# A change to a kernel

A Trainium2 kernel in raw Bass. Each change is traced through the code before it is run; then its result is given, and at the end why.

## The inputs

From the reference program:

~~~python
kernel_name = 'mk_adj_preln_d2_adj_r2_3fe8db'
~~~

The reference program's inputs, by name, type and shape:

~~~text
x: float32 [4096, 128]
adj: float32 [4096, 4096]
L0_gnn_W_msg: float32 [128, 128]
L0_gnn_b_msg: float32 [128]
L0_gnn_W_ih: float32 [384, 128]
L0_gnn_W_hh: float32 [384, 128]
L0_gnn_b_ih: float32 [384]
L0_gnn_b_hh: float32 [384]
L1_gnn_beta: float32 [1]
~~~

## The kernel

This version passes the check below. Parts that the changes do not touch are left out, as marked.

~~~python
import concourse.bass as bass
from concourse import mybir
from contextlib import ExitStack
def gnn_gru_then_masked_attention(
    nc: bass.Bass,
    x: bass.AP,
    adj: bass.AP,
    W_msg: bass.AP,
    b_msg: bass.AP,
    W_ih: bass.AP,
    W_hh: bass.AP,
    b_ih: bass.AP,
    b_hh: bass.AP,
    beta: bass.AP,
    out: bass.AP,
):
    f32, f16, i32 = mybir.dt.float32, mybir.dt.float16, mybir.dt.int32
    ALU = mybir.AluOpType
    ACT = mybir.ActivationFunctionType
    AX = mybir.AxisListType
    N, D = x.shape
    P = 128
    QD = 32
    G = 16
    NT = N // P
    R = 4
    CH = R * P
    NC = N // CH
    PIECE = 512
    NP = N // PIECE
    KB = PIECE // P
    NK = N // P
    SLOTS = 4
    NPAIR = NK // 2
    NGRP = 4
    NWHOLE, NTURN, NSPLIT = 2, 2, 4
    AHEAD = 3
    NB = 4
    W = 2 * D + 1
    LN_EPS = 1e-5
    NEG = 1e9
    H_SCALE = 2.0 ** 8
    A_SCALE = 2.0 ** 10
    Q_SCALE = 2.0 ** 8
    L_SCALE = Q_SCALE * Q_SCALE
    P_LOG_SCALE = 6.931471805599453
    adj_v = adj.rearrange("(c r p) k -> p c r k", p=P, r=R)
    adj_q = adj.rearrange("(c g r) (b a m) -> c b a r g m", r=QD, g=G, a=4, m=P)
    x_v = x.rearrange("(b p j) d -> p b (j d)", p=P, j=R)
    out_v = out.rearrange("(b p j) d -> p b j d", p=P, j=R)
    def tile_cols(ap, j):
        return ap.rearrange("p (i j) -> p j i", j=R)[:, j, :]
    ctx = ExitStack()
    with ctx:
        def sb(name, shape, dt):
            return ctx.enter_context(nc.sbuf_tensor(name, shape, dt))
        def sem(name):
            return ctx.enter_context(nc.semaphore(name))
        ring = sb("adj_ring", [P, SLOTS, R, PIECE], f32)
        xs = sb("xs", [P, NT, D], f32)
# ... lines 61 to 67 left out
        q_hi = sb("q_hi", [P, N], f16)
        q_lo = sb("q_lo", [P, N], f16)
        k_hi = sb("k_hi", [P, N], f16)
        k_lo = sb("k_lo", [P, N], f16)
        vals = sb("vals", [P, NT, W + 1], f16)
        w_nat = sb("w_nat", [P, 7, D], f32)
        wT = sb("wT", [P, 7, D], f32)
        ident = sb("ident", [P, P], f32)
# ... lines 76 to 82 left out
        p_bias = sb("p_bias", [P, 1], f32)
# ... lines 84 to 91 left out
        m_row = sb("m_row", [P, NT], f32)
        h_st = sb("h_st", [P, R, D], f32)
        hT = sb("hT", [P, CH], f32)
        aggT = sb("aggT", [P, CH], f32)
        msgT = sb("msgT", [P, CH], f32)
        rT = sb("rT", [P, CH], f32)
        zT = sb("zT", [P, CH], f32)
        tT = sb("tT", [P, CH], f32)
        nT = sb("nT", [P, CH], f32)
        dT = sb("dT", [P, CH], f32)
        x1_st = sb("x1_st", [P, R, D], f32)
        z1 = sb("z1", [P, R, D], f32)
        h1s = sb("h1s", [P, R, D], f32)
        h1n = sb("h1n", [P, R, D], f32)
        neg_mean = sb("neg_mean", [P, NT], f32)
        h_scale = sb("h_scale", [P, R], f32)
        mxo = sb("mxo", [P, NC * G], f32)
        sq = sb("sq", [P, R, D], f32)
        n2 = sb("n2", [P, R], f32)
        va2 = sb("va2", [P, 2 * R], f32)
        rs2 = sb("rs2", [P, 2 * R], f32)
        c1 = sb("c1", [P, 2 * R], f32)
        c2 = sb("c2", [P, 2 * R], f32)
        p_hi = sb("p_hi", [P, NB, CH], f16)
        p_lo = sb("p_lo", [P, NB, CH], f16)
        m_quad = sb("m_quad", [P, NC, G], f32)
        m_now = sb("m_now", [P, G], f32)
        minus_one = sb("minus_one", [P, 1], f32)
        idle = sb("idle", [P, NP + 1], f32)
        sums = sb("sums", [P, R, W], f32)
        o_den = sb("o_den", [P, R], f32)
        o_t, o_st = x1_st, h_st
        masks = h0[:, :, :].rearrange("p (s r q) d -> p s r (q d)", s=2, r=R)
        ring_q = [ring[:, s, :, :].rearrange("p r n -> p (r n)").rearrange("p (g m) -> p g m", g=G)
                  for s in range(SLOTS)]
        turned_mask = turned[:, :, :, :].rearrange("p a b n -> p (a b) n")
        ps = ctx.enter_context(nc.psum_tensor("ps", [P, 8, 512], f32))
        tile2 = [ps[:, 2 * b:2 * b + 2, :].rearrange("p a n -> p (a n)") for b in range(2)]
        AGG, G5, G6, G7 = (ps[:, b, :] for b in (4, 5, 6, 7))
        accs = [ps[:, 4 + r, :] for r in range(R)]
        s_x = [sem(f"x_loaded{g}") for g in range(2)]
        s_w = sem("weights_loaded")
        s_b = sem("biases_loaded")
        s_ring = [sem(f"ring_loaded{s}") for s in range(SLOTS)]
        s_ring1 = [sem(f"ring_loaded_again{s}") for s in range(SLOTS)]
        s_ident0 = sem("ident_zeroed")
        s_ident = sem("ident_ready")
# ... lines 139 to 183 left out
        s_vh = sem("vals_hi_ready")
        s_qkl = sem("qk_lo_ready")
        s_vl = sem("vals_lo_ready")
        s_m = sem("row_max_ready")
        s_ma = sem("mask_taken")
        s_mk = sem("mask_ready")
        s_mq = sem("odd_mask_ready")
        s_tm = sem("mask_tile_turned")
        s_am = sem("mask_added")
        s_s = sem("logits_ready")
        s_p = sem("probs_ready")
        s_pl = sem("probs_lo_ready")
        s_pv = sem("probs_used")
        s_accd = sem("acc_evacuated_by_dve")
        s_acca = sem("acc_evacuated_by_act")
        s_den = sem("denominators_inverted")
        s_o = sem("output_staged")
        s_out = sem("out_stored")
        def even(p):
            return p % 4 < 2
        def n_of(p):
            return p // 4 * 2 + p % 2
        ODD = [p for p in range(NPAIR) if not even(p)]
        GATE = 14
        def nth(c, p):
            return NPAIR // 2 * c + n_of(p)
        def tile_of(n):
            return n // 8 * 2 + n % 2, n % 8 // 2, n % 2 == 1
        block = ctx.enter_context(nc.Block())
        @block.sync
        def _(sp):
            def load(c, pc, waits, layer):
                for semaphore, value in waits:
                    sp.wait_ge(semaphore, value)
                slot = pc % SLOTS
                if pc % 2:
                    for a in range(4):
                        sp.dma_start(ring_q[slot][QD * a:QD * (a + 1), :, :],
                                     adj_q[c, pc, a, :, :, :]).then_inc((s_ring1 if layer else s_ring)[slot], 16)
                else:
                    sp.dma_start(ring[:, slot, :, :], adj_v[:, c, :, pc * PIECE:(pc + 1) * PIECE])\
                      .then_inc((s_ring1 if layer else s_ring)[slot], 16)
            def free0(c, pc):
                return [(s_mxd, NP * c + pc + 1)]
            def free1(c, pc):
                return [(s_tm if pc % 2 else s_ma, NK // 2 * c + KB * (pc // 2 + 1))]
            def before(c, pc, free):
                return free(c - 1, pc + NP - SLOTS) if pc < SLOTS else free(c, pc - SLOTS)
            for pc in range(NP):
                load(0, pc, before(0, pc, free0) if pc >= SLOTS else [], 0)
            with sp.Fori(1, NC) as c:
                for pc in range(NP):
                    load(c, pc, before(c, pc, free0), 0)
            for pc in range(NP):
                load(0, pc, before(0, pc, free1) if pc >= SLOTS else free0(NC - 1, pc + NP - SLOTS), 1)
            def store(c):
                sp.wait_ge(s_o, c + 1)
                sp.dma_start(out_v[:, c, :, :], o_st[:, :, :]).then_inc(s_out, 16)
            with sp.Fori(1, NC) as c:
                for pc in range(NP):
                    if pc == 6:
                        store(c - 1)
                    load(c, pc, before(c, pc, free1), 1)
            store(NC - 1)
            sp.wait_ge(s_out, 16 * NC)
        @block.gpsimd
        def _(pool):
            seq = [0]
            def link(ins):
                seq[0] += 1
                ins.then_inc(pool_seq, 1)
                pool.wait_ge(pool_seq, seq[0])
            nc.gpsimd.memset(ident[:, :], 0.0).then_inc(s_ident0, 1)
            pool.wait_ge(s_ident0, 1)
            nc.gpsimd.affine_select(out=ident[:, :], in_=ident[:, :], compare_op=ALU.not_equal, fill=1.0,
                                    base=0, pattern=[[-1, P]], channel_multiplier=1).then_inc(s_ident, 1)
            nc.gpsimd.memset(minus_one[:, :], -1.0)
            nc.gpsimd.memset(vals[:, :, 2 * D:2 * D + 1], H_SCALE).then_inc(s_ones, 1)
            def lo(c, p):
                n = nth(c, p)
                b = n_of(p) % NSPLIT
                pool.wait_ge(s_hi, n + 1)
                nc.gpsimd.tensor_tensor(split_lo[:, b, :], turned[:, n_of(p) % NTURN, :, :].rearrange("p j n -> p (j n)"),
                                        split_hi[:, b, :], ALU.subtract).then_inc(s_lo, 1)
            def scale_h0(m):
                pool.wait_ge(s_z0, m + 1)
                pool.wait_ge(s_rs0, min(m, 1) + 1)
                s8 = slice(8 * m, 8 * m + 8)
                nc.gpsimd.tensor_tensor(h0[:, s8, :], h0[:, s8, :], rs[:, s8].unsqueeze(2).broadcast_to([P, 8, D]),
                                        ALU.mult).then_inc(s_h0, 1)
            def stage_h(g):
                pool.wait_ge(s_h0, NGRP)
                nc.gpsimd.tensor_copy(h_st[:, :, :], h0[:, bass.ds(g * R, R), :]).then_inc(s_hst, 1)
            def gate(g, base):
                pool.wait_ge(s_nT, g + 1)
                nc.gpsimd.tensor_tensor(dT[:, :], hT[:, :], nT[:, :], ALU.subtract).then_inc(pool_seq, 1)
                pool.wait_ge(pool_seq, base + 1)
                nc.gpsimd.tensor_tensor(dT[:, :], dT[:, :], zT[:, :], ALU.mult).then_inc(pool_seq, 1)
                pool.wait_ge(pool_seq, base + 2)
                nc.gpsimd.tensor_tensor(dT[:, :], dT[:, :], nT[:, :], ALU.add).then_inc(s_g, 1)
            def h1(g):
                pool.wait_ge(s_rs, g + 1)
                nc.gpsimd.tensor_tensor(h1s[:, :, :], z1[:, :, :], h_scale[:, :].unsqueeze(2).broadcast_to([P, R, D]),
                                        ALU.mult).then_inc(s_h1, 1)
            def vals_lo(g):
                pool.wait_ge(s_vh, g + 1)
                nc.gpsimd.tensor_tensor(vals[:, bass.ds(g * R, R), 0:D], h1s[:, :, :],
                                        vals[:, bass.ds(g * R, R), D:2 * D], ALU.subtract).then_inc(s_vl, 1)
            scale_h0(0)
            for p in ODD:
                lo(0, p)
                if p == 3:
                    for m in range(1, NGRP):
                        scale_h0(m)
            stage_h(0)
            def chunk0(c, older):
                for p in ODD:
                    if p == GATE:
                        gate(c - 1, 2 * (c - 1))
                    lo(c, p)
                    if older and p == 7:
                        h1(c - 2)
                    if older and p == 11:
                        vals_lo(c - 2)
                stage_h(c)
# ... lines 309 to 311 left out
            def hold(i):
                nc.gpsimd.tensor_tensor(idle[:, i:i + 1], ident[:, 0:1], ident[:, 0:1], ALU.mult)
            def mask(c, pc):
                slot = pc % SLOTS
                if pc == 1:
                    pool.wait_ge(s_m, c + 1)
                pool.wait_ge(s_ring1[slot], 64 * (2 * c + 1 + pc // SLOTS))
                hold(pc)
                nc.gpsimd.tensor_scalar(ring[:, slot, :, :], ring[:, slot, :, :], -1.0, NEG * L_SCALE,
                                        ALU.add, ALU.mult).then_inc(pool_mask, 1)
                pool.wait_ge(pool_mask, NP // 2 * c + pc // 2 + 1)
                nc.gpsimd.tensor_tensor(ring_q[slot], ring_q[slot], m_now[:, :].unsqueeze(2)
                                        .broadcast_to([P, G, P]), ALU.subtract).then_inc(s_mq, 1)
            def output(c, first):
                pool.wait_ge(s_den, c + 1)
                nc.gpsimd.tensor_tensor(o_t[:, :, :], sums[:, :, 0:D], sums[:, :, D:2 * D], ALU.add).then_inc(pool_out, 1)
                pool.wait_ge(pool_out, 2 * c + 1)
                nc.gpsimd.tensor_tensor(o_t[:, :, :], o_t[:, :, :], o_den[:, :].unsqueeze(2).broadcast_to([P, R, D]),
                                        ALU.mult).then_inc(pool_out, 1)
                pool.wait_ge(pool_out, 2 * c + 2)
                if not first:
                    pool.wait_ge(s_out, 16 * c)
                hold(NP)
                nc.gpsimd.tensor_tensor(o_st[:, :, :], o_t[:, :, :], xs[:, bass.ds(c * R, R), :], ALU.add).then_inc(s_o, 1)
            h1(NC - 2)
            vals_lo(NC - 2)
# ... lines 338 to 342 left out
            def chunk1(c, first):
                for pc in (1, 3, 5, 7):
                    if pc == 5:
                        output(c - 1, first)
                    mask(c, pc)
# ... lines 348 to 352 left out
        def _(act):
# ... lines 354 to 370 left out
            def h_z(m):
                act.wait_ge(s_st, min(m, 1) + 1)
                for t in range(8 * m, 8 * m + 8):
                    last = nc.scalar.activation(h0[:, t, :], xs[:, t, :], ACT.Relu, bias=neg_mean[:, t:t + 1])
                last.then_inc(s_z0, 1)
            def h_hi(m):
                act.wait_ge(s_h0, m + 1)
                nc.scalar.activation(h0_hi[:, 4 * m:4 * m + 4, :], h0[:, 8 * m + 4:8 * m + 8, :], ACT.Copy,
                                     scale=H_SCALE).then_inc(s_h0hi, 1)
# ... lines 380 to 397 left out
            def take_agg(g):
                act.wait_ge(s_agg, NPAIR * (g + 1))
                nc.scalar.activation(aggT[:, :], AGG, ACT.Copy, scale=1.0 / (H_SCALE * A_SCALE)).then_inc(s_aggT, 1)
            def take_qk(g):
                act.wait_ge(s_qps, g + 1)
                nc.scalar.activation(q_hi[:, bass.ds(g * CH, CH)], G6, ACT.Copy, scale=Q_SCALE)
                nc.scalar.activation(k_hi[:, bass.ds(g * CH, CH)], G6, ACT.Copy,
                                     scale=k_scale[:, :]).then_inc(s_qk, 1)
# ... lines 406 to 418 left out
            def late(g, p):
                if p == 2:
                    act.wait_ge(s_z1, g + 1)
                    for r in range(R):
                        last = nc.scalar.activation(sq[:, r, :], z1[:, r, :], ACT.Square, accum_out=n2[:, r:r + 1])
                    last.then_inc(s_n2, 1)
                if p == 7:
                    take_qk(g)
                if p == 9:
                    act.wait_ge(s_h1, g + 1)
                    nc.scalar.activation(vals[:, bass.ds(g * R, R), D:2 * D], h1s[:, :, :], ACT.Copy).then_inc(s_vh, 1)
# ... lines 430 to 443 left out
            def chunk0(c, older, final):
                for p in range(2, NPAIR):
                    evacuate(c, p)
                    gru(c - 1, p)
                    if older:
                        late(c - 2, p)
                if not final:
                    evacuate(c + 1, 0)
                    evacuate(c + 1, 1)
                take_agg(c)
# ... lines 454 to 457 left out
            def less_one(c, m, r):
                pc = 2 * m
                if r == 0:
                    act.wait_ge(s_ring1[pc % SLOTS], 16 * (2 * c + 1 + pc // SLOTS))
                nc.scalar.activation(masks[:, m % 2, r, :], ring[:, pc % SLOTS, r, :], ACT.Identity,
                                     bias=minus_one[:, :]).then_inc(s_ma, 1)
            for p in range(2, NPAIR):
                gru(NC - 1, p)
# ... lines 466 to 471 left out
            def probs(c, n):
                U = NK * c + n
                if tile_of(n)[2]:
                    act.wait_ge(s_am, NK // 2 * c + n // 2 + 1)
                else:
                    act.wait_ge(s_s, U + 1)
                if not (isinstance(c, int) and U < NB):
                    act.wait_ge(s_pv, U - NB + 1)
                nc.scalar.activation(p_hi[:, n % NB, :], ps[:, n % NB, :], ACT.Exp,
                                     bias=p_bias[:, :], scale=1.0 / L_SCALE)
                nc.scalar.activation(ps[:, n % NB, :], ps[:, n % NB, :], ACT.Exp,
                                     bias=p_bias[:, :], scale=1.0 / L_SCALE).then_inc(s_p, 1)
            def take_sums(c, first):
                act.wait_ge(s_pv, NK * (c + 1))
                if not first:
                    act.wait_ge(s_o, c)
                for r in (2, 3):
                    nc.scalar.activation(sums[:, r, :], accs[r][:, 0:W], ACT.Copy).then_inc(s_acca, 1)
            def chunk1(c, age, final):
                for n in range(NK):
                    if age and n == 2:
                        take_sums(c - 1, age == 1)
                    probs(c, n)
                    r, m = (n + 1) % 8, (n + 1) // 8 + 1
                    if r < R and (m < NGRP or not final) and not (n < 7 and age == 0):
                        less_one(*((c, m) if m < NGRP else (c + 1, m - NGRP)), r)
            chunk1(0, 0, False)
            chunk1(1, 1, False)
            with act.Fori(2, NC - 1) as c:
                chunk1(c, 2, False)
            chunk1(NC - 1, 2, True)
            take_sums(NC - 1, False)
        @block.vector
        def _(dve):
            seq = [0]
            def link(ins):
                seq[0] += 1
                ins.then_inc(dve_seq, 1)
                dve.wait_ge(dve_seq, seq[0])
            def rsqrt(y, a, t, h, chain):
                chain(nc.vector.tensor_scalar(y.bitcast(i32), a.bitcast(i32), -0.5, float(0x5F3759DF), ALU.mult, ALU.add))
                chain(nc.vector.tensor_scalar(h, a, -0.5, None, ALU.mult))
                for _ in range(3):
                    chain(nc.vector.tensor_tensor(t, y, y, ALU.mult))
                    chain(nc.vector.tensor_tensor(t, t, h, ALU.mult))
                    chain(nc.vector.scalar_tensor_tensor(out=y, in0=t, scalar=1.5, in1=y, op0=ALU.add, op1=ALU.mult))
            def statistics(t0, t1):
                dve.wait_ge(s_x[1] if t0 else s_x[0], 16)
                for t in range(t0, t1):
                    last = nc.vector.bn_stats(stats[:, t, :], xs[:, t, :])
                link(last)
# ... lines 523 to 525 left out
                s8 = slice(t0, t1)
                nc.vector.tensor_scalar(neg_mean[:, s8], mv[:, s8, 0], -1.0, None, ALU.mult).then_inc(s_st, 1)
                link(nc.vector.tensor_scalar(va[:, s8], mv[:, s8, 1], LN_EPS, None, ALU.add))
                rsqrt(rs[:, s8], va[:, s8], nt1[:, s8], nt2[:, s8], link)
                nc.vector.tensor_scalar(rs[:, s8], rs[:, s8], 1.0, None, ALU.mult).then_inc(s_rs0, 1)
            def h_lo(m):
                dve.wait_ge(s_h0hi, m + 1)
                nc.vector.scalar_tensor_tensor(out=h0_lo[:, 4 * m:4 * m + 4, :], in0=h0[:, 8 * m + 4:8 * m + 8, :],
                                               scalar=H_SCALE, in1=h0_hi[:, 4 * m:4 * m + 4, :],
                                               op0=ALU.mult, op1=ALU.subtract).then_inc(s_h0lo, 1)
            def turn(c, p):
                n, pc, j0 = nth(c, p), p // 2, 2 * (p % 2)
                if p % 2 == 0:
                    dve.wait_ge(s_ring[pc % SLOTS], 64 * (2 * c + 1 + pc // SLOTS))
                if p >= 6 or not (isinstance(c, int) and c == 0):
                    dve.wait_ge(s_lo, n - NTURN + 1)
                nc.vector.transpose(turned[:, n_of(p) % NTURN, :, :],
                                    ring_q[pc % SLOTS].rearrange("p g (c j) -> p j g c", c=QD)
                                    [:, j0:j0 + 2, :, :]).then_inc(s_tn, 1)
            def row_max(c, pc):
                if pc % 2 == 0:
                    dve.wait_ge(s_t, nth(c, 2 * pc + 1) + 1)
                    nc.vector.tensor_reduce(mx[:, pc // 2, bass.ds(c, 1), :].rearrange("p a r -> p (a r)"),
                                            ring[:, pc % SLOTS, :, :], AX.X, ALU.max).then_inc(s_mxd, 1)
                else:
                    nc.vector.tensor_reduce(mxq[:, pc // 2, bass.ds(c * G, G)], ring_q[pc % SLOTS], AX.X,
                                            ALU.max).then_inc(s_mxd, 1)
            LINKS, NORM_LINKS = 3, 12
            def gru(g, stage):
                done = [1 if stage == "x1" else 0]
                def link_g(ins):
                    done[0] += 1
                    ins.then_inc(dve_gru, 1)
                    dve.wait_ge(dve_gru, LINKS * g + done[0])
                def link_n(ins):
                    done[0] += 1
                    ins.then_inc(dve_norm, 1)
                    dve.wait_ge(dve_norm, NORM_LINKS * g + done[0])
                if stage == "t":
                    dve.wait_ge(s_nps, g + 1)
                    link_g(nc.vector.scalar_tensor_tensor(out=tT[:, :], in0=G6, scalar=b_h[:, 2:3], in1=rT[:, :],
                                                          op0=ALU.add, op1=ALU.mult))
                    nc.vector.tensor_tensor(tT[:, :], G7, tT[:, :], ALU.add).then_inc(s_tT, 1)
                if stage == "x1":
                    x1 = xs[:, bass.ds(g * R, R), :]
                    dve.wait_ge(s_gps, g + 1)
                    nc.vector.tensor_tensor(x1_st[:, :, :], G5.rearrange("p (r d) -> p r d", r=R), x1,
                                            ALU.add).then_inc(s_x1, 1)
                    dve.wait_ge(s_x1, g + 1)
                    nc.vector.tensor_scalar(xs[:, bass.ds(g * R, 2), :], x1_st[:, 0:2, :], 1.0, None, ALU.mult)
                    for r in range(R):
                        last = nc.vector.bn_stats(stats[:, r, :], x1_st[:, r, :])
                    link_g(last)
                    nc.vector.tensor_scalar(xs[:, bass.ds(g * R + 2, 2), :], x1_st[:, 2:4, :], 1.0, None, ALU.mult)
                    for r in range(R):
                        last = nc.vector.bn_aggr(mv[:, r, :], stats[:, r, :])
                    link_g(last)
                    for r in range(R):
                        last = nc.vector.tensor_scalar(z1[:, r, :], x1_st[:, r, :], mv[:, r, 0:1], 0.0,
                                                       ALU.subtract, ALU.max)
                    last.then_inc(s_z1, 1)
                    nc.vector.tensor_scalar(va2[:, 0:R], mv[:, 0:R, 1], LN_EPS, None, ALU.add)
                if stage == "norm":
                    dve.wait_ge(s_n2, g + 1)
                    link_n(nc.vector.tensor_scalar(va2[:, R:2 * R], n2[:, :], 1e-30, None, ALU.max))
                    rsqrt(rs2[:, :], va2[:, :], c1[:, :], c2[:, :], link_n)
                    nc.vector.tensor_scalar(h_scale[:, :], rs2[:, 0:R], H_SCALE, None, ALU.mult).then_inc(s_rs, 1)
                    for r in range(R):
                        last = nc.vector.tensor_scalar(h1n[:, r, :], z1[:, r, :], rs2[:, R + r:R + r + 1], None,
                                                       ALU.mult)
                    last.then_inc(s_h1n, 1)
                if stage == "qk":
                    dve.wait_ge(s_qk, g + 1)
                    cols = bass.ds(g * CH, CH)
                    nc.vector.scalar_tensor_tensor(out=q_lo[:, cols], in0=G6, scalar=Q_SCALE, in1=q_hi[:, cols],
                                                   op0=ALU.mult, op1=ALU.subtract)
                    nc.vector.scalar_tensor_tensor(out=k_lo[:, cols], in0=G6, scalar=k_scale[:, :], in1=k_hi[:, cols],
                                                   op0=ALU.mult, op1=ALU.subtract).then_inc(s_qkl, 1)
            statistics(0, 8)
            turn(0, 2)
# ... lines 606 to 616 left out
            turn(1, 2)
            dve.wait_ge(s_b, 64)
            nc.vector.tensor_tensor(b_rz[:, :], b_i[:, 0:2], b_h[:, 0:2], ALU.add)
            nc.vector.tensor_scalar(k_scale[:, :], bt[:, :], Q_SCALE, None, ALU.mult)
            link(nc.vector.tensor_scalar(bt_neg[:, :], bt[:, :], -1.0, None, ALU.mult))
            link(nc.vector.tensor_tensor(p_bias[:, :], bt[:, :], bt_neg[:, :], ALU.max))
            nc.vector.tensor_scalar(p_bias[:, :], p_bias[:, :], -1.0, P_LOG_SCALE, ALU.mult, ALU.add).then_inc(s_bias, 1)
            def chunk0(c, older, final):
                row_max(c, 0)
# ... lines 626 to 651 left out
            gru(NC - 2, "norm")
            dve.wait_ge(s_mxd, NP * NC)
            link(nc.vector.tensor_reduce(mxo[:, :], mxq[:, :, :].rearrange("p h t -> p t h"), AX.X, ALU.max))
            mo = mxo[:, :].rearrange("p (c r q) -> p c r q", c=NC, r=R)
# ... lines 656 to 667 left out
            link(last)
            nc.vector.tensor_scalar(m_now[:, :], m_quad[:, 0, :], 1.0, None, ALU.mult).then_inc(s_m, 1)
            gru(NC - 2, "qk")
            def scale_mask(c, m, r):
                dve.wait_ge(s_ma, NK // 2 * c + KB * m + r + 1)
                last = nc.vector.tensor_scalar(masks[:, m % 2, r, :], masks[:, m % 2, r, :], NEG * L_SCALE,
                                               m_row[:, bass.ds(c * R + r, 1)], ALU.mult, ALU.subtract)
                if r == R - 1:
                    last.then_inc(s_mk, 1)
            for stage in ("t", "x1", "norm", "qk"):
                gru(NC - 1, stage)
                if stage == "t":
                    for r in range(R):
                        scale_mask(0, 0, r)
                    dve.wait_ge(s_nT, NC)
                    link(nc.vector.tensor_tensor(dT[:, :], hT[:, :], nT[:, :], ALU.subtract))
                    link(nc.vector.tensor_tensor(dT[:, :], dT[:, :], zT[:, :], ALU.mult))
                    nc.vector.tensor_tensor(dT[:, :], dT[:, :], nT[:, :], ALU.add).then_inc(s_g, 1)
                    for r in range(R):
                        scale_mask(0, 1, r)
            def turn_mask(c, i):
                slot, j = (i // KB * 2 + 1) % SLOTS, i % KB
                if j == 0:
                    dve.wait_ge(s_mq, NP // 2 * c + i // KB + 1)
                nc.vector.transpose(turned_mask[:, i % 4, :],
                                    ring_q[slot].rearrange("p g (c j) -> p j g c", c=QD)[:, j, :, :]).then_inc(s_tm, 1)
            def add_mask(c, i):
                bank = ps[:, (2 * i + 1) % NB, :]
                dve.wait_ge(s_s, NK * c + 2 * i + 2)
                dve.wait_ge(s_tm, NK // 2 * c + i + 1)
                nc.vector.tensor_tensor(bank, bank, turned_mask[:, i % 4, :], ALU.add).then_inc(s_am, 1)
            def probs_lo(c, n):
                dve.wait_ge(s_p, NK * c + n + 1)
                nc.vector.tensor_tensor(p_lo[:, n % NB, :], ps[:, n % NB, :], p_hi[:, n % NB, :],
                                        ALU.subtract).then_inc(s_pl, 1)
            def take_sums(c, first):
                dve.wait_ge(s_pv, NK * (c + 1))
                if not first:
                    dve.wait_ge(s_o, c)
                for r in (0, 1):
                    nc.vector.tensor_scalar(sums[:, r, :], accs[r][:, 0:W], 1.0, None, ALU.mult).then_inc(s_accd, 1)
            def invert(c):
                dve.wait_ge(s_accd, 2 * (c + 1))
                dve.wait_ge(s_acca, 2 * (c + 1))
                nc.vector.reciprocal(o_den[:, :], sums[:, :, 2 * D]).then_inc(s_den, 1)
            def chunk1(c, age, final):
                for n in range(NK):
                    i = n // 2 + 1
                    if n % 2 and (i < NK // 2 or not final):
                        add_mask(*((c, i) if i < NK // 2 else (c + 1, i - NK // 2)))
                    if n + 1 < NK or not final:
                        probs_lo(*((c, n + 1) if n + 1 < NK else (c + 1, 0)))
                    i += 2
                    if n % 2 and (i < NK // 2 or not final):
                        turn_mask(*((c, i) if i < NK // 2 else (c + 1, i - NK // 2)))
                    r, m = n % 8, n // 8 + 1
                    if r < R and (m < NGRP or not final) and not (m == 1 and age == 0):
                        scale_mask(*((c, m) if m < NGRP else (c + 1, m - NGRP)), r)
                    if n == 19 and not final:
                        nc.vector.tensor_scalar(m_now[:, :], m_quad[:, bass.ds(c + 1, 1), :].rearrange("p a m -> p (a m)"),
                                                1.0, None, ALU.mult).then_inc(s_m, 1)
                    if age and n == 1:
                        invert(c - 1)
                take_sums(c, age == 0)
            for i in range(3):
                turn_mask(0, i)
            add_mask(0, 0)
            probs_lo(0, 0)
            chunk1(0, 0, False)
            with dve.Fori(1, NC - 1) as c:
                chunk1(c, 1, False)
            chunk1(NC - 1, 1, True)
            invert(NC - 1)
        @block.tensor
        def _(pe):
            def block_T(dst, src, first=True):
                return nc.tensor.matmul(dst, lhsT=src, rhs=ident[:, :], start=first, stop=True,
                                        is_transpose=True, skip_group_check=True)
            pe.wait_ge(s_w, 48)
            pe.wait_ge(s_ident, 1)
            for i in range(7):
                last = block_T(ps[:, 6 + i // 4, (i % 4) * P:(i % 4 + 1) * P], w_nat[:, i, :])
            last.then_inc(s_wps, 1)
            def transposes(c, p):
                n, pc = nth(c, p), p // 2
                if p % 2 == 0:
                    pe.wait_ge(s_ring[pc % SLOTS], 16 * (2 * c + 1 + pc // SLOTS))
                if p >= 4 or not (isinstance(c, int) and c == 0):
                    pe.wait_ge(s_w32, n - 1)
                for b in range(2):
                    for r in range(R):
                        last = block_T(tile2[p % 2][:, b * CH + r * P:b * CH + (r + 1) * P],
                                       tile_cols(ring[:, pc % SLOTS, r, :], 2 * (p % 2) + b))
                last.then_inc(s_t, 1)
            def aggregate(c, p):
                n, first_chunk = nth(c, p), isinstance(c, int) and c == 0
                if first_chunk and p % 2 == 0:
                    pe.wait_ge(s_h0 if even(p) else s_h0lo, p // 4 + 1)
                pe.wait_ge(s_w32 if even(p) else s_lo, n + 1)
                if p == 0 and not first_chunk:
                    pe.wait_ge(s_aggT, c)
                for b in range(2):
                    k, cols = 2 * p + b, slice(b * CH, (b + 1) * CH)
# ... lines 771 to 780 left out
                last.then_inc(s_agg, 1)
            def gru(g, p, older=True):
                if p == 1:
                    pe.wait_ge(s_hst, g + 1)
                    if older:
                        pe.wait_ge(s_x1, g)
                    for r in range(R):
                        last = block_T(tile_cols(G5, r), h_st[:, r, :])
                    last.then_inc(s_hTps, 1)
                if p == 2:
                    pe.wait_ge(s_aggT, g + 1)
                    nc.tensor.matmul(G7, lhsT=wT[:, 0, :], rhs=aggT[:, :], start=True, stop=True).then_inc(s_mps, 1)
                if p == 5:
                    pe.wait_ge(s_msg, g + 1)
                    for gate, dst in ((0, G7), (1, G5)):
                        nc.tensor.matmul(dst, lhsT=wT[:, 1 + gate, :], rhs=msgT[:, :], start=True, stop=False)
                        last = nc.tensor.matmul(dst, lhsT=wT[:, 4 + gate, :], rhs=hT[:, :], start=False, stop=True)
                    last.then_inc(s_rzps, 1)
                if p == 8:
                    pe.wait_ge(s_rz, g + 1)
                    if older:
                        pe.wait_ge(s_qkl, g)
                    nc.tensor.matmul(G6, lhsT=wT[:, 6, :], rhs=hT[:, :], start=True, stop=True)
                    nc.tensor.matmul(G7, lhsT=wT[:, 3, :], rhs=msgT[:, :], start=True, stop=True).then_inc(s_nps, 1)
                if p == 12:
                    pe.wait_ge(s_g, g + 1)
                    for r in range(R):
                        last = block_T(G5[:, r * P:(r + 1) * P], tile_cols(dT[:, :], r))
                    last.then_inc(s_gps, 1)
            def late(g, p):
                if p == 4:
                    pe.wait_ge(s_h1n, g + 1)
                    for r in range(R):
                        last = block_T(tile_cols(G6, r), h1n[:, r, :])
                    last.then_inc(s_qps, 1)
            def chunk0(c, age, final):
                for p in range(NPAIR):
                    if even((p + 3) % NPAIR) and not (final and p + 3 >= NPAIR):
                        transposes(c if p + 3 < NPAIR else c + 1, (p + 3) % NPAIR)
                    aggregate(c, p)
                    if age >= 1:
                        gru(c - 1, p, older=age >= 2)
                    if age >= 2:
                        late(c - 2, p)
            pe.wait_ge(s_wsb, 2)
            transposes(0, 0)
            transposes(0, 1)
# ... lines 828 to 836 left out
            def logits(c, n):
                pc, j, odd = tile_of(n)
                U = NK * c + n
                if not odd and j == 0:
                    pe.wait_ge(s_mk, NGRP * c + pc // 2 + 1)
                if not (isinstance(c, int) and U < NB):
                    pe.wait_ge(s_pl, U - NB + 1)
                bank = ps[:, n % NB, :]
                if not odd:
# ... lines 846 to 853 left out
            def weigh(c, n):
                pc, j, _ = tile_of(n)
                pe.wait_ge(s_pl, NK * c + n + 1)
                for r in range(R):
                    if n == 0 and not (isinstance(c, int) and c == 0):
                        pe.wait_ge(s_accd if r < 2 else s_acca, 2 * c - 1 + r % 2)
                    hi = (tile_cols(p_hi[:, n % NB, :], r), 0)
                    lo = (tile_cols(p_lo[:, n % NB, :], r), D)
# ... lines 862 to 864 left out
                                                skip_group_check=True)
                last.then_inc(s_pv, 1)
            def chunk1(c, final):
                for n in range(NK):
                    if n + AHEAD < NK:
                        logits(c, n + AHEAD)
                    elif not final:
                        logits(c + 1, n + AHEAD - NK)
                    weigh(c, n)
            pe.wait_ge(s_qkl, NC)
            pe.wait_ge(s_vl, NC)
            pe.wait_ge(s_ones, 1)
            for n in range(AHEAD):
                logits(0, n)
            chunk1(0, False)
            with pe.Fori(1, NC - 1) as c:
                chunk1(c, False)
            chunk1(NC - 1, True)
_INS = ["x", "adj", "L0_gnn_W_msg", "L0_gnn_b_msg", "L0_gnn_W_ih", "L0_gnn_W_hh", "L0_gnn_b_ih", "L0_gnn_b_hh",
        "L1_gnn_beta"]
_OUTS = [((4096, 128), "float32")]
def kernel(**inputs):
    import numpy as _np
    import concourse.bacc as _bacc
    from concourse import mybir as _mybir
    from concourse.bass_utils import run_bass_kernel_spmd as _run
    nc = _bacc.Bacc("TRN2", target_bir_lowering=False, num_devices=1)
    arrays, args = {}, []
    for name in _INS:
        a = _np.ascontiguousarray(inputs[name])
        arrays[f"in_{name}_dram"] = a
        args.append(nc.dram_tensor(f"in_{name}_dram", a.shape, _mybir.dt.from_np(a.dtype), kind="ExternalInput").ap())
    for i, (shape, dtype) in enumerate(_OUTS):
        dt = _mybir.dt.from_np(_np.dtype(dtype))
        args.append(nc.dram_tensor(f"out_{i}_dram", shape, dt, kind="ExternalOutput").ap())
    gnn_gru_then_masked_attention(nc, *args)
    r = _run(nc, [arrays], core_ids=[0])
    return r.results[0]["out_0_dram"]
~~~

## The check

Each version is built for the chip and then run in the instruction-level simulator with its race detector on. The run must end, and the outputs must be finite and agree with the reference within bounds. A version can fail by a data race, a semaphore race, a deadlock, NaN or inf, wrong values, a read of memory that it has not written, or a refusal by the build. The simulator fills memory that was never written with NaN and refuses most reads of bytes that still belong to an earlier tile.

## Change 1, to the kernel above

~~~diff
--- before.py
+++ after.py
@@ -38,6 +38,8 @@
     NB = 4
     W = 2 * D + 1
     LN_EPS = 1e-5
+    EPS = 1e-7
+    NORM_INV_MAX = 0.7071
     NEG = 1e9
     H_SCALE = 2.0 ** 8
     A_SCALE = 2.0 ** 10
@@ -117,6 +119,12 @@
         m_quad = sb("m_quad", [P, NC, G], f32)
         m_now = sb("m_now", [P, G], f32)
         minus_one = sb("minus_one", [P, 1], f32)
+        norm_inv = sb("norm_inv", [P, NT], f32)
+        norm_t = sb("norm_t", [P, R], f32)
+        worst = sb("worst", [P, QD], f32)
+        worst_t = sb("worst_t", [P, QD], f32)
+        flag = sb("flag", [P, 1], i32)
+        idle_v = sb("idle_v", [P, 1], f32)
         idle = sb("idle", [P, NP + 1], f32)
         sums = sb("sums", [P, R, W], f32)
         o_den = sb("o_den", [P, R], f32)
@@ -199,6 +207,21 @@
         s_den = sem("denominators_inverted")
         s_o = sem("output_staged")
         s_out = sem("out_stored")
+        s_flag = sem("eps_flag_ready")
+        pool_norm = sem("pool_norm")
+        dve_gen = sem("gen_dve")
+        s_gring = sem("gen_ring_loaded")
+        s_gma = sem("gen_mask_taken")
+        s_gmk = sem("gen_mask_ready")
+        s_gdiag = sem("gen_diagonals_ready")
+        s_gbc = sem("gen_norms_broadcast")
+        s_gs = sem("gen_products_ready")
+        s_gl = sem("gen_logits_ready")
+        s_gp = sem("gen_probs_ready")
+        s_gpl = sem("gen_probs_lo_ready")
+        s_gpv = sem("gen_probs_used")
+        s_gacc = sem("gen_acc_evacuated")
+        s_go = sem("gen_output_staged")
         def even(p):
             return p % 4 < 2
         def n_of(p):
@@ -246,6 +269,16 @@
                     load(c, pc, before(c, pc, free1), 1)
             store(NC - 1)
             sp.wait_ge(s_out, 16 * NC)
+            sp.wait_ge(s_flag, 1)
+            with sp.If(sp.value_load(flag[0:1, 0:1], min_val=0, max_val=1) > 0):
+                with sp.Fori(0, NC) as c:
+                    for pc in range(NP):
+                        sp.wait_ge(s_gma, NP * c + pc + 1)
+                        sp.dma_start(ring[:, 0, :, :], adj_v[:, c, :, pc * PIECE:(pc + 1) * PIECE])\
+                          .then_inc(s_gring, 16)
+                    sp.wait_ge(s_go, c + 1)
+                    sp.dma_start(out_v[:, c, :, :], o_st[:, :, :]).then_inc(s_out, 16)
+                sp.wait_ge(s_out, 2 * 16 * NC)
         @block.gpsimd
         def _(pool):
             seq = [0]
@@ -285,6 +318,9 @@
                 pool.wait_ge(s_rs, g + 1)
                 nc.gpsimd.tensor_tensor(h1s[:, :, :], z1[:, :, :], h_scale[:, :].unsqueeze(2).broadcast_to([P, R, D]),
                                         ALU.mult).then_inc(s_h1, 1)
+                nc.gpsimd.tensor_tensor(norm_t[:, :], va2[:, 0:R], rs2[:, 0:R], ALU.mult).then_inc(pool_norm, 1)
+                pool.wait_ge(pool_norm, g + 1)
+                nc.gpsimd.tensor_tensor(norm_inv[:, bass.ds(g * R, R)], norm_t[:, :], rs2[:, R:2 * R], ALU.mult)
             def vals_lo(g):
                 pool.wait_ge(s_vh, g + 1)
                 nc.gpsimd.tensor_tensor(vals[:, bass.ds(g * R, R), 0:D], h1s[:, :, :],
@@ -501,6 +537,14 @@
                 chunk1(c, 2, False)
             chunk1(NC - 1, 2, True)
             take_sums(NC - 1, False)
+            act.wait_ge(s_flag, 1)
+            with act.If(act.value_load(flag[0:1, 0:1], min_val=0, max_val=1) > 0):
+                with act.Fori(0, NC) as c:
+                    for n in range(NK):
+                        act.wait_ge(s_gl, NK * c + n + 1)
+                        nc.scalar.activation(p_hi[:, 0, :], ps[:, 0, :], ACT.Exp, bias=p_bias[:, :], scale=1.0 / L_SCALE)
+                        nc.scalar.activation(ps[:, 0, :], ps[:, 0, :], ACT.Exp, bias=p_bias[:, :],
+                                             scale=1.0 / L_SCALE).then_inc(s_gp, 1)
         @block.vector
         def _(dve):
             seq = [0]
@@ -728,7 +772,21 @@
                                                 1.0, None, ALU.mult).then_inc(s_m, 1)
                     if age and n == 1:
                         invert(c - 1)
+                    if age == 0 and n == 14:
+                        choose_path()
                 take_sums(c, age == 0)
+            def choose_path():
+                dve.wait_ge(s_vl, NC)
+                link(nc.vector.memset(worst[:, :], 0.0))
+                link(nc.vector.tensor_reduce(worst[:, 0:1], norm_inv[:, :], AX.X, ALU.max))
+                link(nc.vector.transpose(worst_t[:, :], worst[:, :]))
+                link(nc.vector.tensor_reduce(worst[:, 0:1], worst_t[:, :], AX.X, ALU.max))
+                for a in range(4):
+                    last = nc.vector.tensor_scalar(worst_t[0:1, a:a + 1], worst[QD * a:QD * a + 1, 0:1], 1.0, None,
+                                                   ALU.mult)
+                link(last)
+                link(nc.vector.tensor_reduce(worst[0:1, 0:1], worst_t[0:1, 0:4], AX.X, ALU.max))
+                nc.vector.tensor_scalar(flag[0:1, :], worst[0:1, 0:1], NORM_INV_MAX, None, ALU.is_gt).then_inc(s_flag, 1)
             for i in range(3):
                 turn_mask(0, i)
             add_mask(0, 0)
@@ -738,6 +796,64 @@
                 chunk1(c, 1, False)
             chunk1(NC - 1, 1, True)
             invert(NC - 1)
+            diag, ones, a_row, fac = (t[:, :] for t in (hT, rT, msgT, tT))
+            diag = diag.rearrange("p (r n) -> p r n", r=R)
+            GEN_LINKS = NP + 3 * NK + 5
+            def general(c):
+                done = [0]
+                def link_c(ins):
+                    done[0] += 1
+                    ins.then_inc(dve_gen, 1)
+                    dve.wait_ge(dve_gen, GEN_LINKS * c + done[0] + 2)
+                for r in range(R):
+                    last = nc.vector.tensor_scalar(diag[:, r, :], ident[:, :], norm_inv[:, bass.ds(c * R + r, 1)], None,
+                                                   ALU.mult)
+                last.then_inc(s_gdiag, 1)
+                dve.wait_ge(s_gbc, c + 1)
+                link_c(nc.vector.tensor_scalar(a_row, ps[:, 2, :], EPS, None, ALU.mult))
+                for pc in range(NP):
+                    dve.wait_ge(s_gring, 16 * (NP * c + pc + 1))
+                    link_c(nc.vector.tensor_scalar(masks[:, 0, :, :], ring[:, 0, :, :], -1.0, NEG * L_SCALE,
+                                                   ALU.add, ALU.mult))
+                    for r in range(R):
+                        last = nc.vector.tensor_scalar(masks[:, 0, r, :], masks[:, 0, r, :],
+                                                       m_row[:, bass.ds(c * R + r, 1)], None, ALU.subtract)
+                        if r == 0:
+                            last.then_inc(s_gma, 1)
+                    last.then_inc(s_gmk, 1)
+                    for j in range(KB):
+                        n = KB * pc + j
+                        dve.wait_ge(s_gs, NK * c + n + 1)
+                        link_c(nc.vector.tensor_scalar(fac, a_row, norm_inv[:, n:n + 1], 1.0, ALU.mult, ALU.add))
+                        link_c(nc.vector.reciprocal(fac, fac))
+                        link_c(nc.vector.tensor_tensor(fac, ps[:, 1, :], fac, ALU.mult))
+                        nc.vector.tensor_tensor(ps[:, 0, :], ps[:, 0, :], fac, ALU.add).then_inc(s_gl, 1)
+                        dve.wait_ge(s_gp, NK * c + n + 1)
+                        nc.vector.tensor_tensor(p_lo[:, 0, :], ps[:, 0, :], p_hi[:, 0, :], ALU.subtract).then_inc(s_gpl, 1)
+                dve.wait_ge(s_gpv, NK * (c + 1))
+                for r in range(R):
+                    last = nc.vector.tensor_scalar(sums[:, r, :], accs[r][:, 0:W], 1.0, None, ALU.mult)
+                link_c(last)
+                nc.vector.tensor_scalar(idle_v[:, :], minus_one[:, :], 1.0, None, ALU.mult).then_inc(s_gacc, 1)
+                link_c(nc.vector.reciprocal(o_den[:, :], sums[:, :, 2 * D]))
+                link_c(nc.vector.tensor_tensor(o_t[:, :, :], sums[:, :, 0:D], sums[:, :, D:2 * D], ALU.add))
+                for r in range(R):
+                    last = nc.vector.tensor_scalar(o_t[:, r, :], o_t[:, r, :], o_den[:, r:r + 1], None, ALU.mult)
+                link_c(last)
+                dve.wait_ge(s_out, 16 * (NC + c))
+                nc.vector.tensor_tensor(o_st[:, :, :], o_t[:, :, :], xs[:, bass.ds(c * R, R), :], ALU.add).then_inc(s_go, 1)
+                assert done[0] == GEN_LINKS, done
+            dve.wait_ge(s_flag, 1)
+            with dve.If(dve.value_load(flag[0:1, 0:1], min_val=0, max_val=1) > 0):
+                dve.wait_ge(s_o, NC)
+                nc.vector.memset(ones, 1.0).then_inc(dve_gen, 1)
+                dve.wait_ge(dve_gen, 1)
+                nc.vector.tensor_scalar(idle_v[:, :], minus_one[:, :], 1.0, None, ALU.mult).then_inc(s_gacc, 1)
+                nc.vector.tensor_scalar(fac[:, 0:1], minus_one[:, :], 1.0, None, ALU.mult).then_inc(s_gma, 1)
+                nc.vector.tensor_scalar(fac[:, 1:2], minus_one[:, :], 1.0, None, ALU.mult).then_inc(dve_gen, 1)
+                dve.wait_ge(dve_gen, 2)
+                with dve.Fori(0, NC) as c:
+                    general(c)
         @block.tensor
         def _(pe):
             def block_T(dst, src, first=True):
@@ -880,6 +996,40 @@
             with pe.Fori(1, NC - 1) as c:
                 chunk1(c, False)
             chunk1(NC - 1, True)
+            def general(c):
+                pe.wait_ge(s_gdiag, c + 1)
+                for r in range(R):
+                    last = nc.tensor.matmul(tile_cols(ps[:, 2, :], r), lhsT=rT[:, 0:P], rhs=hT[:, r * P:(r + 1) * P],
+                                            start=True, stop=True, skip_group_check=True)
+                last.then_inc(s_gbc, 1)
+                for n in range(NK):
+                    pc, j = n // KB, n % KB
+                    if j == 0:
+                        pe.wait_ge(s_gmk, NP * c + pc + 1)
+                    for r in range(R):
+                        block_T(ps[:, 0, r * P:(r + 1) * P], tile_cols(masks[:, 0, r, :], j))
+                    qc = bass.ds(c * CH, CH)
+                    for kk, qq in ((k_hi, q_hi), (k_hi, q_lo), (k_lo, q_hi)):
+                        last = nc.tensor.matmul(ps[:, 1, :], lhsT=tile_cols(kk[:, pc * PIECE:(pc + 1) * PIECE], j),
+                                                rhs=qq[:, qc], start=(qq is q_hi and kk is k_hi), stop=(kk is k_lo))
+                    last.then_inc(s_gs, 1)
+                    pe.wait_ge(s_gpl, NK * c + n + 1)
+                    if n == 0:
+                        pe.wait_ge(s_gacc, c + 1)
+                    for r in range(R):
+                        hi = (tile_cols(p_hi[:, 0, :], r), 0)
+                        lo = (tile_cols(p_lo[:, 0, :], r), D)
+                        for i, (weights, col) in enumerate((hi, lo) if n == 0 else (lo, hi)):
+                            last = nc.tensor.matmul(accs[r][:, col:W], lhsT=weights, rhs=vals[:, n, col:W],
+                                                    start=(n == 0 and i == 0), stop=(n == NK - 1 and i == 1),
+                                                    skip_group_check=True)
+                    last.then_inc(s_gpv, 1)
+            pe.wait_ge(s_flag, 1)
+            with pe.If(pe.value_load(flag[0:1, 0:1], min_val=0, max_val=1) > 0):
+                pe.wait_ge(s_acca, 2 * NC)
+                pe.wait_ge(s_accd, 2 * NC)
+                with pe.Fori(0, NC) as c:
+                    general(c)
 _INS = ["x", "adj", "L0_gnn_W_msg", "L0_gnn_b_msg", "L0_gnn_W_ih", "L0_gnn_W_hh", "L0_gnn_b_ih", "L0_gnn_b_hh",
         "L1_gnn_beta"]
 _OUTS = [((4096, 128), "float32")]
~~~

### Trace

1. The diff in order.
 - Constants `EPS`, `NORM_INV_MAX`.
 - Small SBUF tensors `norm_inv`, `norm_t`, `worst`, `worst_t`, `flag`, `idle_v`.
 - 16 semaphores.
 - SP: a wait on `s_flag`, then a conditional reload of `ring` slot 0 and stores from `o_st`.
 - Pool: two multiplies added to `h1`, reading `va2` and `rs2`, writing `norm_t` and `norm_inv`, with semaphore `pool_norm`.
 - ACT: a conditional pair of Exp per tile in PSUM bank 0.
 - DVE: `choose_path` inside `chunk1(0, 0, False)` at n = 14, and a conditional `general`.
 - PE: a conditional `general` on banks 0, 1, 2 and 4 to 7.

2. Space and names. Per partition the new tensors need 128 + 16 + 128 + 128 + 4 + 4 bytes, under half a KiB, so growth is small. Every new name is created before use. The aliases `hT, rT, msgT, tT` are [P, 512] f32, and `diag` reshapes 512 into 4 by 128. The shapes agree.

3. `choose_path`. It waits `s_vl` >= NC = 8.
 - Does the eighth `vals_lo` come after the eighth `norm_inv` write? `vals_lo(g)` follows `h1(g)` on Pool. The Trainium skill's GPSIMD page says core k does its share of one instruction, then the next, and completion needs all eight cores. `s_vl` = 8 therefore covers `norm_inv`.
 - Can the wait deadlock? PE already has `pe.wait_ge(s_vl, NC)` before its first `logits`, and `probs_lo(0, 0)` needs those logits. The count is reached before n = 14.
 - The `h1(NC - 1)` call itself sits in the left-out lines.

4. The reduction in `choose_path`. The memset of `worst` is linked before the reduce of `norm_inv` [P, 32] into column 0. The 32 by 32 transpose puts each quadrant's maxima on partitions 0, 32, 64, 96. Four single-input copies move them to `worst_t[0:1, a]`, and each is a one-partition read starting at a quadrant. Each dependent step has a `link`, and `seq` increases monotonically because `choose_path` is called once, outside the `Fori`. `flag[0:1, :]` receives 0 or 1 as i32 and raises `s_flag`. Every engine that loads it waits `s_flag` >= 1. No unwritten byte is read.

5. The conditional branch. `norm_inv` is va·rsqrt(va)·rsqrt(n2), about std/|relu(z)|. For ordinary rows of 128 features, |relu(z)| is about std·8, giving about 0.12, below 0.7071, so the flag is expected to be 0. If it were taken, two counts can be checked:
 - `GEN_LINKS` = 8 + 96 + 5 = 109. The body links once for `a_row`, 8 times for the masks, 96 times for factors, and 4 times at the end: 1 + 8 + 96 + 4 = 109.
 - The starting offset 2 matches the two earlier increments of `dve_gen`. `s_gacc` starts at 1, and PE wants c + 1. `s_gma` has one initial increment, and SP wants 8c + pc + 1.

 The counts meet.

6. The additions to Pool `h1`, inputs. `pool.wait_ge(s_rs, g + 1)` stands before them. `s_rs` is raised by the `h_scale` instruction, after `link_n` on the last write of `rs2`; `va2[:, 0:R]` was written earlier on DVE and read by linked instructions. RAW is covered. `pool_norm` counts 1 to 8, and `norm_t` is waited before `norm_inv`. Those reads are sound.

7. The additions to `h1`, reuse. Who next writes `va2[:, 0:R]` and `rs2`, and is that write ordered after the Pool reads? The next writer is DVE `gru(g + 1, "x1")` for `va2` and `gru(g + 1, "norm")` for `rs2`.
 - Middle trip, c = 4: Pool runs `h1(2)` at p == 7, then `gate(3, ...)` at p == 14, whose last op raises `s_g`. PE waits `s_g` before raising `s_gps`, and DVE `x1` for chunk 3 waits `s_gps`. `gate` follows the new multiplies on Pool, so the order holds for g = 0 to 5.

8. Last trips. `h1(NC - 2)`, g = 6, is issued after the chunk loop. The gate for chunk 7 is not on Pool: DVE computes it with `dve.wait_ge(s_nT, NC)` and raises `s_g` itself. The chain that protected step 7 is absent here.
 - What orders Pool's `h1(6)` before DVE's `x1` of chunk 7? In the earlier version the Pool reads were `z1` and `h_scale`, and that instruction carries `.then_inc(s_h1, 1)`. ACT's `late` waits `s_h1` before writing `vals`. If ACT's later `s_nT` follows, DVE inherits the order. The ACT call order is left out, but this is the printed consumer of `s_h1`.
 - The new multiplies are issued after the increment of `s_h1`. `norm_t` raises only `pool_norm`, which only Pool waits on. `norm_inv` raises nothing. Neither is covered by `s_h1`.

9. Could any other printed edge carry it? After `h1(6)` Pool raises `s_vl`, then `pool_mask`, `s_mq`, `pool_out` and `s_o`, and in `h1(NC - 1)` `s_h1` and `pool_norm` again.
 - `s_vl` is waited by PE before attention and in `choose_path`, both after the `gru(NC - 1)` stages on DVE.
 - `s_mq` is waited in `turn_mask`, also after.
 - `s_hst` = 8 comes from `stage_h(7)`, before `h1(6)`.
 - `scale_mask` waits `s_ma` from ACT, which waits `s_ring1` from SP, which waits on `s_mxd` from DVE. No Pool edge appears.
 - DVE `x1` of chunk 7 waits `s_gps` 8, from `s_g` 8, raised by DVE itself.

 So `nc.vector.tensor_scalar(va2[:, 0:R], ...)` for g = 7 has no printed order after Pool's read of `va2[:, 0:R]` in `norm_t` for g = 6. The same holds for `rsqrt(rs2...)` at g = 7: `s_n2` 8 comes from ACT after `s_z1` 8, from DVE, so it says nothing about Pool's read of `rs2`. The left-out tail lines of DVE, PE and ACT could hold another edge and are not guessed at.

10. Does timing hide it? Pool's `h1(6)` starts when `s_rs` = 7, and DVE's rewrite follows several GRU steps, so values probably survive. The architecture page of the Trainium skill says engines synchronize only through semaphores; elapsed time is not an order, and the check runs a race detector.

11. Weighing. The counts, the choosing path and the branch close. The unordered WAR on `va2`, then `rs2`, between Pool's new multiplies in `h1(NC - 2)` and DVE's last GRU chunk stays open in the printed lines and is met before `choose_path`. The forecast is a data race, with a pass possible only if a left-out line or the detector's scope covers it.

Verdict before the run: it fails with a data race (chance of passing: 35 in 100).

### Result

The version failed with a data race.

~~~text
RaceCondition: Single-core race (core 0)
WRITE(va2) without proper synchronization with prior op READ(va2) which is Pool instruction #132, but this WRITE is only synchronized with Pool instructions through #131.
Prior Instruction I-631 :  PL TensorTensor out=[dt.float32@norm_t_set:[[4, 128], [1, 4]]] in=[dt.float32@va2_set:[[8, 128], [1, 4]], dt.float32@rs2_set:[[8, 128], [1, 4]]] op=AluOpType.mult  update:S[pool_norm]++1
Current Instruction I-2851 : DVE TensorScalarPtr out=[dt.float32@va2_set:[[8, 128], [1, 4]]] in=[dt.float32@mv_set+1:[[64, 128], [2, 4]], 0.00001] op0=AluOpType.add reverse0=False op1=AluOpType.bypass reverse1=False apply_transpose=False is_tensor_scalar_addr=False is_scalar_tensor_tensor=False is_tensor_tensor_scan=False negate_second_output=False 
~~~

## Trying a fix

Steps 8 and 9 found it: Pool #132 is the `norm_t` read of `va2`, while DVE's `x1` write is ordered only through #131. Both new multiplies, hence the `rs2` reads too, must precede the `h1s` multiply that raises `s_h1`, whose chain already protects `z1`.

~~~diff
--- before.py
+++ after.py
@@ -317,9 +317,9 @@
             def h1(g):
                 pool.wait_ge(s_rs, g + 1)
-                nc.gpsimd.tensor_tensor(h1s[:, :, :], z1[:, :, :], h_scale[:, :].unsqueeze(2).broadcast_to([P, R, D]),
-                                        ALU.mult).then_inc(s_h1, 1)
                 nc.gpsimd.tensor_tensor(norm_t[:, :], va2[:, 0:R], rs2[:, 0:R], ALU.mult).then_inc(pool_norm, 1)
                 pool.wait_ge(pool_norm, g + 1)
                 nc.gpsimd.tensor_tensor(norm_inv[:, bass.ds(g * R, R)], norm_t[:, :], rs2[:, R:2 * R], ALU.mult)
+                nc.gpsimd.tensor_tensor(h1s[:, :, :], z1[:, :, :], h_scale[:, :].unsqueeze(2).broadcast_to([P, R, D]),
+                                        ALU.mult).then_inc(s_h1, 1)
             def vals_lo(g):
                 pool.wait_ge(s_vh, g + 1)
~~~

With `s_h1` raised by the last of the three multiplies, the order that let DVE overwrite `z1` in `x1` also covers the reads of `va2` and `rs2`. No count or size changes, and `norm_t` waits only on `s_rs` and Pool's own increment, so no cycle arises. The remaining risk is a second fault in `choose_path` or in the conditional code, which the first stop hid. A pass is more likely than not. Chance of passing: 77 in 100.

The patched version passed the check.

The run confirms that raising `s_h1` after both new multiplies removes the race. It does not show whether the conditional `general` code was entered, and the patched version was not run on a chip. The patch rests on a chain from `s_h1` through ACT's left-out call order to DVE's last `x1`; the message's "through #131", the `h1s` multiply just before #132, and the pass bear that chain out. The patch cures the fault and gives up the earlier `s_h1`. "must precede" is too strong: a DVE wait on Pool's increments would also do. "`norm_t` waits only on `s_rs` and Pool's own increment" is false: that wait holds back `norm_inv`.

## Why change 1 failed

The rule, on the Trainium skill's architecture page, is that engines are ordered only by semaphores and that unsynchronized access is a real hazard. Before the change Pool's `h1` read neither `va2` nor `rs2`, so their rewriting needed no edge from Pool; its read of `z1` stood under `s_h1`. A chip is exposed, though how often timing would hit it is not run.

The trace in hindsight. Step 8 decided it and step 9 found no other printed edge; the result agrees with both.

Step 1 is false in "16 semaphores": the diff adds 15, from `s_flag` to `s_go`.

The count of 109 for `GEN_LINKS`, the offset 2, and the bound "g = 0 to 5" recount correctly.

Steps 8 and 9 left the hidden ACT, DVE and PE tails open; the result settles that they hold no edge covering this `va2` read. The later rewrite of `rs2` is not reported by the message, which names `rs2` only as an input of the earlier read; the patched version orders its reads by the same increment of `s_h1`. The conditional `general` branch stays untested by this message.

To carry over. When an engine gains a read of a buffer that another engine rewrites later, check that an increment on the new read, or on a later compute instruction or drain of the same engine, reaches the rewriter before its write. In a loop, check the peeled last trip separately if its work moves to another engine.
